# Moving the early x^T evacuation from ScalarE to VectorE, shifting the feature-maximum pass one pair earlier, and starting a second set of column products ahead of time

A Trainium2 kernel in raw Bass, reviewed for correctness before it was run.

## The reference

~~~python
import numpy as np
import jax
import jax.numpy as jnp
def _softmax(x, axis=-1):
    return jax.nn.softmax(x, axis=axis)
def _gelu(x):
    return jax.nn.gelu(x, approximate=True)
def _silu(x):
    return jax.nn.silu(x)
def _sigmoid(x):
    return jax.nn.sigmoid(x)
def _layernorm(x, axis=-1, eps=1e-05):
    m = jnp.mean(x, axis=axis, keepdims=True)
    v = jnp.var(x, axis=axis, keepdims=True)
    return (x - m) / jnp.sqrt(v + eps)
def _scatter_add(tgt, idx, src, axis=0):
    return tgt.at[idx].add(src)
def _segment_sum(src, seg, n):
    return jax.ops.segment_sum(src, seg, n)
kernel_name = 'mk_adj_resnorm_d1_adj_r2_cad4e9'
def setup_inputs(seed: int=0):
    np.random.seed(seed)
    _w = jnp.asarray
    def _rec_inputs():
        import jax
        import jax.numpy as jnp
        _gk = jax.random.key(seed)
        x = -0.0002928 + 1 * jax.random.normal(jax.random.fold_in(_gk, 1), (4096, 256), jnp.float32)
        _a = jax.random.bernoulli(jax.random.fold_in(_gk, 2), 0.000488281, (4096, 4096))
        _af = _a.astype(jnp.float32)
        adj = _af
        return (x, adj)
    x, adj = _rec_inputs()
    def _L0_gnn_setup():
        import jax, jax.numpy as jnp
        import numpy as np
        SIZE_U = 2048
        SIZE_V = 2048
        N = SIZE_U + SIZE_V
        C_IN = 256
        C_OUT = 256
        EDGE_P = 0.005
        LEAKY_SLOPE = 0.01
        def _xavier_uniform(key, shape):
            fan_in, fan_out = shape
            lim = float(np.sqrt(6.0 / (fan_in + fan_out)))
            return jax.random.uniform(key, shape, jnp.float32, minval=-lim, maxval=lim)
        key = jax.random.key(seed)
        k1, k2, k3, k4 = jax.random.split(key, 4)
        x = jax.random.normal(k1, (N, C_IN), jnp.float32)
        adj = (jax.random.uniform(k2, (N, N)) < EDGE_P).astype(jnp.float32)
        weightr = _xavier_uniform(k3, (C_IN, C_OUT))
        weightd = _xavier_uniform(k4, (C_IN, C_OUT))
        bias = jnp.zeros((C_OUT,), jnp.float32)
        return {'x': x, 'adj': adj, 'weightr': weightr, 'weightd': weightd, 'bias': bias}
    _L0_gnn_all = _L0_gnn_setup()
    _L0_gnn_in = {k: v for k, v in _L0_gnn_all.items() if k in ('weightr', 'weightd', 'bias')}
    del _L0_gnn_all
    return {'x': x, 'adj': adj, 'L0_gnn_weightr': _L0_gnn_in['weightr'], 'L0_gnn_weightd': _L0_gnn_in['weightd'], 'L0_gnn_bias': _L0_gnn_in['bias']}
def reference(x, adj, L0_gnn_weightr, L0_gnn_weightd, L0_gnn_bias):
    import jax
    import jax.numpy as jnp
    def _L0_gnn_ref(x, adj, weightr, weightd, bias):
        import jax, jax.numpy as jnp
        import numpy as np
        SIZE_U = 2048
        SIZE_V = 2048
        N = SIZE_U + SIZE_V
        C_IN = 256
        C_OUT = 256
        EDGE_P = 0.005
        LEAKY_SLOPE = 0.01
        def _xavier_uniform(key, shape):
            fan_in, fan_out = shape
            lim = float(np.sqrt(6.0 / (fan_in + fan_out)))
            return jax.random.uniform(key, shape, jnp.float32, minval=-lim, maxval=lim)
        A = adj + jnp.eye(N, dtype=adj.dtype)
        deg = A.sum(axis=1)
        dinv = jnp.where(deg > 0, jax.lax.rsqrt(deg), 0.0)
        A = A * dinv[:, None] * dinv[None, :]
        R = x[:SIZE_U] @ weightr
        D = x[SIZE_U:] @ weightd
        h = jnp.concatenate([R, D], axis=0)
        out = A @ h + bias
        return jax.nn.leaky_relu(out, negative_slope=LEAKY_SLOPE)
    x = _layernorm(x + _L0_gnn_ref(x, adj, L0_gnn_weightr, L0_gnn_weightd, L0_gnn_bias), axis=-1)
    return x
_drawn_inputs = setup_inputs
def setup_inputs(seed=0):
    import zlib
    import numpy as np
    out = dict(_drawn_inputs(seed))
    spreads = {'L0_gnn_bias': (0.0, 0.1)}
    factors = {}
    for name, (base, spread) in spreads.items():
        noise = np.random.default_rng([zlib.crc32(name.encode()), seed]).standard_normal(out[name].shape)
        drawn = base * np.exp(spread * noise) if base else spread * noise
        out[name] = jnp.asarray(drawn.astype(out[name].dtype))
    for name, factor in factors.items():
        out[name] = (out[name] * factor).astype(out[name].dtype)
    return out
~~~

## The kernel before

This version passed the check below.

Parts that the change does not touch are left out, as marked.

~~~python
import concourse.bass as bass
from concourse import mybir
from contextlib import ExitStack
N = 4096
C = 256
P = 128
TILES = N // P
HALF = TILES // 2
KC = C // P
GROUP = 4
GROUPS = TILES // GROUP
SLOPE = 0.01
EPS = 1e-5
Q = 4
LANES = P // Q
SIDES = 2
PAIRS = HALF // 2
SB = 8
NSB = TILES // SB
UNIT = SB * P
PARTS = 2
BANK = 512
MANTISSA = 23
TOP = 10
F16_MAX = 65000.0
TOP_MIN = 16.0
DEG_MAX = float(N + 1)
def tile_rows(c):
    return c // HALF, c % HALF // 2, c % 2
def split_path(nc, ctx, x, adj, wr, wd, bias, out, flag):
# ... lines 31 to 36 left out
    ALU = mybir.AluOpType
    ACT = mybir.ActivationFunctionType
    AX = mybir.AxisListType
    RMAX = bass.bass_isa.ReduceOp.max
    def sb(name, shape, dt=f32):
        return ctx.enter_context(nc.sbuf_tensor("s_" + name, shape, dt))
    def sem(name):
        return ctx.enter_context(nc.semaphore("s_" + name))
# ... lines 45 to 48 left out
    HELD = {(0, 1): 0, (2, 3): 0, (0, 3): 8, (0, 2): 16, (1, 2): 24, (1, 3): 32}
    DIAG = 40
    RING = {1: (48, 5), 2: (48, 3), 3: (16, 5)}
    SUMS = {0: 54, 1: 58, 2: 50}
    ident32 = store[:, 53, 0:2 * P].bitcast(f32)
    x_cols = store[:, 58:60, :].bitcast(f32)
    weights = store[:, 60:62, :].rearrange("p a b -> p (a b)").bitcast(f32).rearrange(
        "p (s k n) -> p s k n", s=2, k=KC)
# ... lines 57 to 60 left out
    GRANULES = TILES // 2 * Q
    X_UNITS = [24, 32, 26, 34, 28, 36, 30, 38]
    X_AFTER = {1: 1, 3: 2, 7: 3, 11: 4, 15: 5, 19: 6, 23: 7}
    LATE_ORDER = [NSB - 1] + list(range(NSB - 1))
    FIRST = 2
    EARLY = {pair: (2 * pair + 2, 2 * pair + 3) for pair in range(7)}
    LOOKERS = "adad"
# ... lines 68 to 86 left out
    banks = [ctx.enter_context(nc.psum_tensor(f"s_bank{k}", [P, BANK], f32)) for k in range(8)]
    COL_BANKS = banks[4:7]
    deg_bank = banks[7]
    w_ld = [sem(f"w_ld{k}") for k in range(2)]
    bias_ld = sem("bias_ld")
# ... lines 92 to 94 left out
    consts = sem("consts")
    xT_ps, xT_ok = sem("xT_ps"), sem("xT_ok")
    h_ps, h_ok = sem("h_ps"), sem("h_ok")
    hmax_ok = sem("hmax_ok")
    gmax_ok = sem("gmax_ok")
# ... lines 100 to 112 left out
    rows_ok = sem("rows_ok")
    cols_ok = sem("cols_ok")
    col_ps = sem("col_ps")
    scaled_ok = sem("scaled_ok")
    link = sem("link")
# ... lines 118 to 127 left out
    N_CONSTS = 3 + 2 * Q - 1
# ... lines 129 to 142 left out
    def sums(I, b):
        return store[:, SUMS[I] + b, :].bitcast(f32)
    def low(n, part=slice(None)):
        return raw[:, n % 4, part].bitcast(u16).rearrange("p (n t) -> p n t", t=2)[:, :, 0]
    def landed(n):
# ... lines 148 to 157 left out
    COLS = [(I, J, b) for J in range(1, NSB) for I in range(J) for b in range(SB // 2)]
    LAST = NSB - 1
    before = {n: max((m for m in range(n) if COLS[m][0] == COLS[n][0] and COLS[m][2] == COLS[n][2]), default=None)
              for n in range(len(COLS))}
    def rows_taken(I, b):
        return I * (SB // 2) + b + 1
    ENDS = [("row", b) for b in range(SB // 2)]
# ... lines 165 to 167 left out
    ENDS = [ENDS[k] for k in (0, 1, 4, 2, 5, 3)] + ENDS[6:]
    def end_tile(kind, k):
        return LAST * SB + 2 * k if kind == "row" else COLS[k][0] * SB + 2 * COLS[k][2]
    with nc.Block() as block:
        @block.sync
        def _(sp):
            def load_w(s, w):
                sp.dma_start(weights[:, s], w.rearrange("(k p) n -> p k n", p=P)).then_inc(w_ld[s], 16)
            x_v = x.rearrange("(s q g j r) n -> s q j g (r n)", s=SIDES, q=Q, g=PAIRS, j=LANES, r=2)
            def load_x(dst, ld, g, m):
                for q in range(Q):
                    sp.dma_start(dst[q * LANES:(q + 1) * LANES],
                                 x_v[g // PAIRS, q, :, g % PAIRS:g % PAIRS + m]).then_inc(ld, 16)
            def load_early(k):
                load_x(store[:, X_UNITS[k]:X_UNITS[k] + 2, :].bitcast(f32), x_ld[k], 2 * k, 2)
            load_early(0)
            load_w(0, wr)
            adj_v = adj.rearrange("(s a g u r) (t q w) -> s g a q u (r t) w", s=SIDES, a=Q, g=PAIRS, u=LANES, r=2,
                                  t=SIDES, q=Q)
            for n in range(GRANULES):
# ... lines 188 to 191 left out
                for q in range(Q):
                    sp.dma_start(raw[q * LANES:(q + 1) * LANES, n % 4, :].rearrange("p (m w) -> p m w", m=2 * SIDES),
                                 adj_v[pair // PAIRS, pair % PAIRS, a, q]).then_inc(raw_ld[n % 4], 16)
                if n in X_AFTER:
                    load_early(X_AFTER[n])
                if n == 6:
                    load_w(1, wd)
                    sp.dma_start(bias_rows[:, :], bias.partition_broadcast(P)).then_inc(bias_ld, 16)
            sp.wait_ge(conv_ok, GRANULES)
            for n in range(GRANULES - Q, GRANULES):
                sp.wait_ge(*looks(n))
            for I in LATE_ORDER:
                load_x(x_late[:, I * SB:(I + 1) * SB, :].rearrange("p (g r) n -> p g (r n)", r=2), xl_ld[I],
                       I * SB // 2, SB // 2)
            out_v = out.rearrange("(s q g j r) n -> s g q j (r n)", s=SIDES, q=Q, g=PAIRS, j=LANES, r=2)
            for k, end in enumerate(ENDS):
                s, g, _r = tile_rows(end_tile(*end))
                sp.wait_ge(y_ok, k + 1)
                for q in range(Q):
                    sp.dma_start(out_v[s, g, q], y_bufs[q * LANES:(q + 1) * LANES, k % 4, :]).then_inc(
                        stored[k % 4], 16)
            for k in range(4):
                sp.wait_ge(stored[k], 16 * Q * len(ENDS) // 4)
        @block.scalar
        def _(act):
            def look(n):
                act.wait_ge(conv_ok, n + 1)
                nc.scalar.activation(low(n), low(n), ACT.Copy, accum_out=low_bits[:, n:n + 1]).then_inc(chk_act, 1)
            TAKE_ROWS = {Q * ((I + 1) * SB // 2 + 1): I for I in range(LAST)}
            for n in range(GRANULES):
                pair, a = divmod(n, Q)
                if n in TAKE_ROWS:
                    I = TAKE_ROWS[n]
                    act.wait_ge(step_done, (I + 1) * SB)
                    if I == 1:
                        act.wait_ge(h_ps, 2 * PAIRS)
                    for b in range(SB // 2):
                        nc.scalar.copy(sums(I, b), banks[b][:, :]).then_inc(rows_ok, 1)
                if a == Q - 1 and pair >= 1:
                    for b in EARLY.get(pair, ()):
                        act.wait_ge(xT_ps, b + 1)
                        nc.scalar.copy(x_cols[:, b % 2, :], banks[4 + b % 2][:, :]).then_inc(xT_ok, 1)
                act.wait_ge(*landed(n))
                if n % 2 == 0 and n >= 4:
                    act.wait_ge(turned, n // 2 - 1)
                if a == 0 and pair >= 2:
                    act.wait_ge(deg_ps, pair - 1)
                for r in range(2):
                    i = nc.scalar.activation(conv[:, n // 2 % 2, a % 2, r, :],
                                             raw[:, n % 4, r * N // Q:(r + 1) * N // Q], ACT.Copy,
                                             accum_out=row_parts[:, (2 * pair + r) % 4, a:a + 1])
                i.then_inc(conv_ok, 1)
                if n >= 1 and looked_by(n - 1, "a"):
                    look(n - 1)
            if looked_by(GRANULES - 1, "a"):
                look(GRANULES - 1)
            def finish(k):
                act.wait_ge(shift_ok, k + 1)
                for v in range(2):
                    i = nc.scalar.activation(y_bufs[:, k % 4, v * C:(v + 1) * C], z_bufs[:, k % 4, v * C:(v + 1) * C],
                                             ACT.Identity, bias=stat(k, 20 + v), scale=stat(k, 18 + v))
                i.then_inc(y_ok, 1)
            for k in range(len(ENDS)):
                if k >= 4:
                    act.wait_ge(stored[k % 4], 16 * Q * (k // 4))
                finish(k)
        @block.tensor
        def _(pe):
            def turn_x(b):
                if b % 2 == 0:
                    pe.wait_ge(x_ld[b // 2], 16 * Q)
                if b >= 2:
                    pe.wait_ge(xT_ok, b - 1)
                for v in range(2):
                    for k in range(KC):
                        i = nc.tensor.transpose(banks[4 + b % 2][:, (v * KC + k) * P:(v * KC + k + 1) * P],
                                                x_early(b)[:, (v * KC + k) * P:(v * KC + k + 1) * P], ident32)
                i.then_inc(xT_ps, 1)
            def make_features(b):
                pe.wait_ge(w_ld[b // (HALF // 2)], 16)
                pe.wait_ge(xT_ok, b + 1)
                if b >= 1:
                    pe.wait_ge(h_ok, b)
                for v in range(2):
                    for k in range(KC):
                        i = nc.tensor.matmul(banks[6][:, v * C:(v + 1) * C],
                                             x_cols[:, b % 2, (v * KC + k) * P:(v * KC + k + 1) * P],
                                             weights[:, b // (HALF // 2), k, :], start=(k == 0), stop=(k == KC - 1))
                i.then_inc(h_ps, 1)
            pe.wait_ge(consts, 2)
            turn_x(0)
            for b in range(FIRST):
                if b + 1 < FIRST:
                    turn_x(b + 1)
                make_features(b)
            pe.wait_ge(consts, N_CONSTS)
            for b in EARLY[0]:
                turn_x(b)
            def multiply_columns(k, tiles):
                I, J, b = COLS[k]
                for v in range(2):
                    row = I * SB + 2 * b + v
                    for t in tiles:
                        for m in range(PARTS):
                            i = nc.tensor.matmul(COL_BANKS[k % 3][:, v * C:(v + 1) * C], chunk(row, t), part(t, m),
                                                 start=(v == 0 and t == J * SB and m == 0),
                                                 stop=(t == (J + 1) * SB - 1 and m == PARTS - 1),
                                                 skip_group_check=True)
                return i
            begun = 2 * SB - 2
            k_col = 0
            for pair in range(TILES // 2):
                pair_tiles = (2 * pair, 2 * pair + 1)
                I, e = divmod(2 * pair, SB)
                early = EARLY.get(pair)
                if early:
                    make_features(early[0])
                pe.wait_ge(conv_ok, Q * (pair + 1))
                if pair >= 1:
                    pe.wait_ge(deg_ok, pair)
                nc.tensor.matmul(deg_bank[:, pair * 2 * Q:(pair + 1) * 2 * Q], same_lane[:, :],
                                 row_parts[:, 2 * pair % 4:2 * pair % 4 + 2, :].rearrange("p c q -> p (c q)"),
                                 start=True, stop=True).then_inc(deg_ps, 1)
                if early:
                    make_features(early[1])
                if 2 * pair == begun:
                    pe.wait_ge(h_ok, 2 * PAIRS)
                    for k in range(len(COL_BANKS)):
                        multiply_columns(k, range(SB, begun))
                opened = False
                def multiply(row, t, last):
                    nonlocal opened
                    for k in range(PARTS):
                        i = nc.tensor.matmul(banks[row % SB // 2][:, row % 2 * C:(row % 2 + 1) * C],
                                             chunk(row, t), part(t, k), start=row // 2 == pair and not opened,
                                             stop=last and k == PARTS - 1, skip_group_check=True)
                        opened = opened or row // 2 == pair
                    return i
                pe.wait_ge(turned, 2 * (pair + 1))
                if I >= 1:
                    pe.wait_ge(rows_ok, rows_taken(I - 1, e // 2))
                for row in pair_tiles:
                    for t in range(2 * pair):
                        i = multiply(row, t, False)
                    if pair >= SB // 2:
                        i.then_inc(rows_done, 1)
                for b in EARLY.get(pair + 1, ()):
                    turn_x(b)
                for c in pair_tiles:
                    pe.wait_ge(parts_ok, c + 1)
                    for row in pair_tiles:
                        multiply(row, c, False)
                    for k in range(PARTS):
                        i = nc.tensor.matmul(banks[e // 2][:, c % 2 * C:(c % 2 + 1) * C], ident16[:, :], part(c, k),
                                             start=False, stop=c % SB == SB - 1 and k == PARTS - 1,
                                             skip_group_check=True)
                    for row in range(I * SB, 2 * pair):
                        i = multiply(row, c, c % SB == SB - 1)
                    i.then_inc(step_done, 1)
                while c % SB == SB - 1 and k_col < len(COLS) and COLS[k_col][1] == I:
                    if k_col >= 3 and COLS[k_col - 3][1] < LAST:
                        pe.wait_ge(cols_ok, k_col - 2)
                    elif k_col >= 3:
                        pe.wait_ge(z_ok, ENDS.index(("col", k_col - 3)) + 1)
                    multiply_columns(k_col, range(begun if k_col < len(COL_BANKS) else I * SB, (I + 1) * SB)).then_inc(
                        col_ps, 1)
                    k_col += 1
        @block.gpsimd
        def _(pool):
            nc.gpsimd.memset(ident32, 0.0)
            nc.gpsimd.memset(ident16[:, :], 0.0)
            nc.gpsimd.memset(half_neg, -0.5)
            nc.gpsimd.memset(same_lane[:, :], 0.0).then_inc(consts, 1)
            diagonals = [(ident32, 0), (ident16[:, :], 0)] + [(same_lane[:, :], d) for d in range(LANES - P, P, LANES)]
            for n, (m, d) in enumerate(diagonals):
                pool.wait_ge(consts, n + 1)
                nc.gpsimd.affine_select(out=m, in_=m, compare_op=ALU.not_equal, fill=1.0, base=-d,
                                        pattern=[[-1, P]], channel_multiplier=1).then_inc(consts, 1)
            pool.wait_ge(hmax_ok, 1)
            nc.gpsimd.partition_all_reduce(gmax, own_max, P, RMAX).then_inc(gmax_ok, 1)
            for pair in range(TILES // 2):
                both = slice(2 * pair, 2 * pair + 2)
                pool.wait_ge(deg_ok, pair + 1)
                nc.gpsimd.tensor_tensor(dinv[:, both], degs_cl(pair), half_neg, ALU.pow).then_inc(pow_ok, 1)
                if pair == 0:
                    pool.wait_ge(scale_ok, 1)
                if pair >= 2:
                    pool.wait_ge(parts_ok, 2 * pair - 2)
                pool.wait_ge(pow_ok, pair + 1)
                nc.gpsimd.tensor_tensor(up[:, 2 * pair % 4:2 * pair % 4 + 2], dinv[:, both], scales,
                                        ALU.mult).then_inc(up_ok, 1)
            pool.wait_ge(bad_ok, 1)
            nc.gpsimd.partition_all_reduce(bad_all, bad, P, RMAX).then_inc(bad_all_ok, 1)
            def add_x(k):
                t = end_tile(*ENDS[k])
                pool.wait_ge(xl_ld[t // SB], 16 * Q)
                pool.wait_ge(leaky_ok, k + 1)
                zk = z_bufs[:, k % 4, :]
                nc.gpsimd.tensor_tensor(zk, zk, x_late[:, t:t + 2, :].rearrange("p v n -> p (v n)"),
                                        ALU.add).then_inc(res_ok, 1)
            add_x(0)
            for k in range(len(ENDS)):
                if k + 1 < len(ENDS):
                    add_x(k + 1)
                pool.wait_ge(var_ok, k + 1)
# ... lines 397 to 401 left out
        def _(dve):
# ... lines 403 to 408 left out
            for q in range(Q):
                i = nc.vector.memset(own_quad[q * LANES:(q + 1) * LANES, q:q + 1], 1.0)
            then(i)
            def turn_half(pair, h, cols):
                src = conv[:, h].rearrange("p a r w -> p (a r w)").bitcast(u32).rearrange(
                    "p (a r J m) -> p r J a m", a=2, r=2, J=NSB)
                for J in cols:
                    for c in (2 * pair, 2 * pair + 1):
                        I, e = divmod(c, SB)
                        if J < I and e >= RING[I][1]:
                            dve.wait_ge(rows_done, c - RING[I][1] + 1 - SB)
                        elif J < I and I == 2:
                            dve.wait_ge(rows_done, (I - 1) * SB)
                        elif J < I and I == LAST or J > I and I == 2:
                            dve.wait_ge(col_ps, ready_after(c) + 1)
                        elif J > I and I == 1:
                            dve.wait_ge(xT_ps, SB // 2 * (pair - SB // 2 + 1))
                        elif J == I and I >= 1:
                            dve.wait_ge(step_done, I * SB)
                        dst = store[:, unit(c, J), :].bitcast(u32).rearrange(
                            "p (g a u) -> p a g u", a=Q, u=LANES)[:, 2 * h:2 * h + 2]
                        i = nc.vector.transpose(dst, src[:, c % 2, J].rearrange("p a (g u) -> p a g u", u=LANES))
                return i
            head = {}
            def begin_half(pair, h):
                dve.wait_ge(conv_ok, Q * pair + 2 * h + 2)
                for n in (Q * pair + 2 * h, Q * pair + 2 * h + 1):
                    if looked_by(n, "d"):
                        look(n)
            def turn_head(pair, halves, cols):
                for h in halves:
                    begin_half(pair, h)
                    turn_half(pair, h, cols)
                    head[pair, h] = cols
            def turn(pair, between=None):
                for h in range(2):
                    if (pair, h) not in head:
                        begin_half(pair, h)
                    if h == 1 and between:
                        between()
                    turn_half(pair, h, [J for J in range(NSB) if J not in head.get((pair, h), ())]).then_inc(turned, 1)
            def look(n):
                first, second = (low(n, slice(v * N // Q, (v + 1) * N // Q)) for v in range(2))
                nc.vector.tensor_tensor_reduce(out=first, in0=first, in1=second, scale=1.0, scalar=0.0, op0=ALU.add,
                                               op1=ALU.max, accum_out=low_bits[:, n:n + 1]).then_inc(chk_dve, 1)
            def ready_after(c):
                I, e = divmod(c, SB)
                return {2: e // 2, 3: SB // 2 + (e * I + I - 1) // 2}[I]
            def degrees(pair):
                dve.wait_ge(deg_ps, pair + 1)
                for r in range(2):
                    c = 2 * pair + r
                    i = nc.vector.tensor_tensor_reduce(out=quad_sums[r], in0=deg_bank[:, c * Q:(c + 1) * Q],
                                                       in1=own_quad[:, :], scale=1.0, scalar=1.0, op0=ALU.mult,
                                                       op1=ALU.add, accum_out=degs[:, c:c + 1])
                then(i)
                if pair >= 2:
                    dve.wait_ge(up_ok, pair - 1)
                nc.vector.tensor_scalar(degs_cl(pair), degs[:, 2 * pair:2 * pair + 2], 1.0, None,
                                        ALU.max).then_inc(deg_ok, 1)
            def make_parts(c):
                dve.wait_ge(up_ok, c // 2 + 1)
                if c % 2 == 1:
                    dve.wait_ge(parts_ok, c)
                f = up[:, c % 4:c % 4 + 1]
                then(nc.vector.tensor_scalar(part(c, 0), feats[:, c + 1, :], f, None, ALU.mult))
                nc.vector.scalar_tensor_tensor(part(c, 1), feats[:, c + 1, :], f, part(c, 0), ALU.mult,
                                               ALU.subtract).then_inc(parts_ok, 1)
            def keep_turned(b):
                dve.wait_ge(xT_ps, b + 1)
                nc.vector.tensor_copy(x_cols[:, b % 2, :], banks[4 + b % 2][:, :]).then_inc(xT_ok, 1)
            def keep_product(b):
                dve.wait_ge(h_ps, b + 1)
                nc.vector.tensor_copy(products(b), banks[6][:, :]).then_inc(h_ok, 1)
            def largest(b):
                dve.wait_ge(h_ok, b + 1)
                return nc.vector.tensor_reduce(hmax[:, b:b + 1], feats[:, 2 * b + 1:2 * b + 3, :], AX.XY, ALU.max,
                                               apply_absolute_value=True)
            for b in range(FIRST):
                keep_turned(b)
            for b in range(FIRST):
                keep_product(b)
                i = largest(b)
            then(i)
            nc.vector.tensor_reduce(own_max, hmax[:, 0:FIRST], AX.X, ALU.max).then_inc(hmax_ok, 1)
            turned_to = 0
            AHEAD = {1: range(PAIRS, 3 * PAIRS // 2), 2: range(3 * PAIRS // 2, 2 * PAIRS)}
            dve.wait_ge(gmax_ok, 1)
            then(nc.vector.tensor_scalar(ebits, gmax, 2.0 ** -100, None, ALU.max))
            then(nc.vector.tensor_scalar(ebits.bitcast(i32), ebits.bitcast(i32), 0x7F800000, None, ALU.bitwise_and))
            nc.vector.tensor_scalar(unscale.bitcast(i32), ebits.bitcast(i32), float(-(TOP << MANTISSA)), None, ALU.add)
            for r in range(2):
                i = nc.vector.tensor_scalar(scales[:, r:r + 1].bitcast(i32), ebits.bitcast(i32), -1.0,
                                            float((254 + TOP) << MANTISSA), ALU.mult, ALU.add)
            i.then_inc(scale_ok, 1)
            def add_columns(n):
                I, J, b = COLS[n]
                dve.wait_ge(col_ps, n + 1)
                if before[n] is None:
                    dve.wait_ge(rows_ok, rows_taken(I, b))
                else:
                    dve.wait_ge(cols_ok, before[n] + 1)
                nc.vector.tensor_tensor(sums(I, b), COL_BANKS[n % 3][:, :], sums(I, b), ALU.add).then_inc(cols_ok, 1)
            def scale_sums(n):
                I, b = divmod(n, SB // 2)
                dve.wait_ge(bias_ld, 16)
                if I == LAST - 1:
                    dve.wait_ge(rows_ok, rows_taken(I, b))
                else:
                    dve.wait_ge(cols_ok, before[COLS.index((I, LAST, b))] + 1)
                for v in range(2):
                    t = I * SB + 2 * b + v
                    half = sums(I, b)[:, v * C:(v + 1) * C]
                    i = nc.vector.scalar_tensor_tensor(half, half, down[:, t:t + 1], bias_rows[:, :],
                                                       ALU.mult, ALU.add)
                i.then_inc(scaled_ok, 1)
            SCALE_SUMS = {12: (0, 1, 2, 3), 13: (4, 5, 6, 7), 14: (8, 9), 15: (10, 11)}
            for pair in range(TILES // 2):
                I, e = divmod(2 * pair, SB)
                if pair == 0:
                    for b in EARLY[pair]:
                        keep_turned(b)
                def mid():
                    degrees(pair)
                    if pair in EARLY:
                        keep_product(EARLY[pair][0])
                if turned_to <= pair:
                    turn(turned_to, between=mid)
                    turned_to += 1
                else:
                    mid()
                if FIRST <= pair < PAIRS:
                    largest(pair)
                for c in (2 * pair, 2 * pair + 1):
                    make_parts(c)
                if pair in EARLY:
                    keep_product(EARLY[pair][1])
                for b in SCALE_SUMS.get(pair, ()):
                    scale_sums(b)
                if I >= 2 and turned_to < (I + 1) * SB // 2 and turned_to == pair + 1:
                    turn(turned_to)
                    turned_to += 1
                if e < SB - 2:
                    continue
                down_I = slice(I * SB, (I + 1) * SB)
                then(nc.vector.tensor_scalar(down[:, down_I], dinv[:, down_I], unscale, None, ALU.mult))
                if I == LAST:
                    break
                if I == 0:
                    turn_head(turned_to, (0,), (0, 2, 3))
                else:
                    for b in AHEAD[I]:
                        largest(b)
                    if I == 1:
                        turn_head(turned_to, (0, 1), (0, 1))
                for n in range(len(COLS)):
                    if COLS[n][1] == I:
                        add_columns(n)
                        nxt = 2 * turned_to + 1
                        if nxt - c - 1 < RING[I + 1][1] and ready_after(nxt) <= n:
                            turn(turned_to)
                            turned_to += 1
            for n in range(GRANULES - Q, GRANULES):
                dve.wait_ge(*looks(n))
            nc.vector.tensor_reduce(own_max, low_bits[:, :], AX.X, ALU.max)
            then(nc.vector.tensor_scalar(good[:, :], degs[:, :], 1.0, None, ALU.is_ge))
            then(nc.vector.scalar_tensor_tensor(good[:, :], degs[:, :], DEG_MAX, good[:, :], ALU.is_le, ALU.mult))
            then(nc.vector.tensor_reduce(ebits, good[:, :], AX.X, ALU.min))
            then(nc.vector.tensor_scalar(ebits, ebits, 1.0, None, ALU.is_lt))
            then(nc.vector.scalar_tensor_tensor(bad, own_max, 0.0, ebits, ALU.is_gt, ALU.max))
            then(nc.vector.tensor_reduce(own_max, hmax[:, :], AX.X, ALU.max))
            then(nc.vector.tensor_scalar(ebits, own_max, scales[:, 0:1], F16_MAX, ALU.mult, ALU.is_gt))
# ... lines 581 to 584 left out
            def ending_in(k):
                kind, n = ENDS[k]
                t = end_tile(kind, n)
                if kind == "col":
                    dve.wait_ge(col_ps, n + 1)
                if k >= 4:
                    dve.wait_ge(y_ok, k - 3)
                for v in range(2):
                    half = slice(v * C, (v + 1) * C)
                    if kind == "row":
                        bank, rest = banks[n][:, half], bias_rows[:, :]
                    else:
                        bank, rest = COL_BANKS[n % 3][:, half], sums(COLS[n][0], COLS[n][2])[:, half]
                    i = nc.vector.scalar_tensor_tensor(z_bufs[:, k % 4, half], bank, down[:, t + v:t + v + 1], rest,
                                                       ALU.mult, ALU.add)
# ... lines 600 to 603 left out
            def ending_norm(k):
# ... lines 605 to 611 left out
                mv = stat(k, 12, 4).rearrange("p (v t) -> p v t", t=2)
                nc.vector.tensor_scalar(stat(k, 22, 2), mv[:, :, 0], -1.0, None, ALU.mult)
                nc.vector.tensor_scalar(stat(k, 16, 2), mv[:, :, 1], EPS, None, ALU.add).then_inc(var_ok, 1)
            dve.wait_ge(step_done, TILES)
            dve.wait_ge(scaled_ok, LAST * SB // 2)
            ending_in(0)
            for k in range(len(ENDS)):
                late = k >= len(ENDS) - 3
                if late:
                    ending_norm(k)
                if k + 1 < len(ENDS):
                    ending_in(k + 1)
                if not late:
# ... lines 625 to 627 left out
def dense_path(nc, ctx, x, adj, wr, wd, bias, out):
    f32 = mybir.dt.float32
    ALU = mybir.AluOpType
    ACT = mybir.ActivationFunctionType
    AX = mybir.AxisListType
    def sb(name, shape):
        return ctx.enter_context(nc.sbuf_tensor("g_" + name, shape, f32))
    def pb(name, shape):
        return ctx.enter_context(nc.psum_tensor("g_" + name, shape, f32))
    def sem(name):
        return ctx.enter_context(nc.semaphore("g_" + name))
    adj_rows = [sb(f"adj_rows{u}", [P, N]) for u in range(2)]
    x_rows = [sb(f"x_rows{u}", [P, C]) for u in range(2)]
    x_cols = [sb(f"x_cols{u}", [P, KC * P]) for u in range(2)]
    adj_cols = [sb(f"adj_cols{u}", [P, GROUP * P]) for u in range(2)]
    weights = sb("weights", [P, 2, KC, C])
# ... lines 644 to 673 left out
    LINKS_A = 3
    LINKS_B = 6
    with nc.Block() as block:
# ... lines 677 to 696 left out
        @block.scalar
        def _(act):
            with act.Fori(0, TILES // 2) as pair:
                i = pair * 2
                for u in range(2):
                    act.wait_ge(a_xT_ps, i + u + 1)
                    nc.scalar.copy(x_cols[u][:, :], cols_ps[u][:, 0:KC * P]).then_inc(a_xT, 1)
            with act.Fori(0, TILES // 2) as pair:
                i = pair * 2
                for u in range(2):
                    for g in range(GROUPS):
                        act.wait_ge(b_T_ps, (i + u) * GROUPS + g + 1)
                        nc.scalar.copy(adj_cols[g % 2][:, :], cols_ps[g % 2][:, :]).then_inc(b_T, 1)
        @block.tensor
        def _(pe):
            pe.wait_ge(ident_ok, 3)
            pe.wait_ge(const_ld, 48)
            for s in range(2):
                with pe.Fori(s * HALF // 2, (s + 1) * HALF // 2) as pair:
                    i = pair * 2
                    for u in range(2):
                        pe.wait_ge(a_ld[u], i * 16 + 32)
                        for k in range(KC):
                            t = nc.tensor.transpose(cols_ps[u][:, k * P:(k + 1) * P],
                                                    x_rows[u][:, k * P:(k + 1) * P], ident[:, :])
                        t.then_inc(a_xT_ps, 1)
                        pe.wait_ge(a_xT, i + u + 1)
                        for k in range(KC):
                            m = nc.tensor.matmul(prod_ps[u][:, :], x_cols[u][:, k * P:(k + 1) * P],
                                                 weights[:, s, k, :], start=(k == 0), stop=(k == KC - 1))
                        m.then_inc(a_prod, 1)
            pe.wait_ge(a_feat, TILES)
            def transposes(u, g):
                for j in range(GROUP):
# ... lines 731 to 733 left out
                t.then_inc(b_T_ps, 1)
            with pe.Fori(0, TILES // 2) as pair:
                i = pair * 2
                for u in range(2):
                    pe.wait_ge(b_ld[u], i * 16 + 32)
                    transposes(u, 0)
                    for g in range(GROUPS):
                        if g + 1 < GROUPS:
                            transposes(u, g + 1)
                        pe.wait_ge(b_T, (i + u) * GROUPS + g + 1)
                        for j in range(GROUP):
                            c = g * GROUP + j
# ... lines 746 to 771 left out
        def _(dve):
            with dve.Fori(0, TILES // 2) as pair:
                i = pair * 2
                for u in range(2):
# ... lines 776 to 788 left out
                    nc.vector.tensor_scalar(feats[:, bass.ds(t, 1), :], prod_ps[u][:, :], dinv[:, bass.ds(t, 1)],
                                            None, ALU.mult).then_inc(a_feat, 1)
            dve.wait_ge(const_ld, 48)
            with dve.Fori(0, TILES // 2) as pair:
                i = pair * 2
                for u in range(2):
# ... lines 795 to 810 left out
                    link(nc.vector.tensor_tensor(stats[:, 8:9], stats[:, 1:2], stats[:, 4:5], ALU.subtract))
                    nc.vector.tensor_scalar(stats[:, 9:10], stats[:, 6:7], 0.5, None, ALU.mult)
                    nc.vector.tensor_scalar(stats[:, 11:12], stats[:, 7:8], 1.0 / C, EPS, ALU.mult, ALU.add)
                    link(nc.vector.tensor_tensor(stats[:, 10:11], stats[:, 8:9], stats[:, 8:9], ALU.mult))
# ... lines 815 to 819 left out
def program(nc, x, adj, wr, wd, bias, out):
    with ExitStack() as ctx:
        flag = ctx.enter_context(nc.sbuf_tensor("flag", [P, 1], mybir.dt.int32))
# ... lines 823 to 827 left out
_INS = ['x', 'adj', 'L0_gnn_weightr', 'L0_gnn_weightd', 'L0_gnn_bias']
def kernel(**inputs):
# ... lines 830 to 835 left out
    for name in _INS:
        a = _np.ascontiguousarray(inputs[name])
        arrays[f"in_{name}_dram"] = a
        args.append(nc.dram_tensor(f"in_{name}_dram", a.shape, _mybir.dt.from_np(a.dtype), kind="ExternalInput").ap())
    args.append(nc.dram_tensor("out_0_dram", (N, C), _mybir.dt.float32, kind="ExternalOutput").ap())
# ... lines 841 to 844 left out
~~~

## The change

The change takes the copies of the turned x tiles out of ScalarE's conversion loop. VectorE now makes them between the two halves of the adjacency turn in pairs 1 to 6. The feature-maximum reduction moves from the head of a pair to the tail of the pair before it, off the path to `make_parts`. TensorE also starts column products 4, 5 and 6 at pair 9 over the tiles already available, as it already did for 0, 1 and 2 at pair 7, which shortens the burst at the end of super-block 2.

~~~diff
--- before.py
+++ after.py
@@ -226,12 +226,8 @@
                     if I == 1:
                         act.wait_ge(h_ps, 2 * PAIRS)
                     for b in range(SB // 2):
                         nc.scalar.copy(sums(I, b), banks[b][:, :]).then_inc(rows_ok, 1)
-                if a == Q - 1 and pair >= 1:
-                    for b in EARLY.get(pair, ()):
-                        act.wait_ge(xT_ps, b + 1)
-                        nc.scalar.copy(x_cols[:, b % 2, :], banks[4 + b % 2][:, :]).then_inc(xT_ok, 1)
                 act.wait_ge(*landed(n))
                 if n % 2 == 0 and n >= 4:
                     act.wait_ge(turned, n // 2 - 1)
                 if a == 0 and pair >= 2:
@@ -297,9 +293,10 @@
                                                  start=(v == 0 and t == J * SB and m == 0),
                                                  stop=(t == (J + 1) * SB - 1 and m == PARTS - 1),
                                                  skip_group_check=True)
                 return i
-            begun = 2 * SB - 2
+            BEGIN = {SB - 1: (0, 1, 2), SB + 1: (4, 5, 6)}
+            begun = {k: 2 * pair for pair, ks in BEGIN.items() for k in ks}
             k_col = 0
             for pair in range(TILES // 2):
                 pair_tiles = (2 * pair, 2 * pair + 1)
                 I, e = divmod(2 * pair, SB)
@@ -313,12 +310,14 @@
                                  row_parts[:, 2 * pair % 4:2 * pair % 4 + 2, :].rearrange("p c q -> p (c q)"),
                                  start=True, stop=True).then_inc(deg_ps, 1)
                 if early:
                     make_features(early[1])
-                if 2 * pair == begun:
-                    pe.wait_ge(h_ok, 2 * PAIRS)
-                    for k in range(len(COL_BANKS)):
-                        multiply_columns(k, range(SB, begun))
+                for k in BEGIN.get(pair, ()):
+                    if k < len(COL_BANKS):
+                        pe.wait_ge(h_ok, 2 * PAIRS)
+                    else:
+                        pe.wait_ge(cols_ok, k - 2)
+                    multiply_columns(k, range(I * SB, 2 * pair))
                 opened = False
                 def multiply(row, t, last):
                     nonlocal opened
                     for k in range(PARTS):
@@ -352,10 +351,9 @@
                     if k_col >= 3 and COLS[k_col - 3][1] < LAST:
                         pe.wait_ge(cols_ok, k_col - 2)
                     elif k_col >= 3:
                         pe.wait_ge(z_ok, ENDS.index(("col", k_col - 3)) + 1)
-                    multiply_columns(k_col, range(begun if k_col < len(COL_BANKS) else I * SB, (I + 1) * SB)).then_inc(
-                        col_ps, 1)
+                    multiply_columns(k_col, range(begun.get(k_col, I * SB), (I + 1) * SB)).then_inc(col_ps, 1)
                     k_col += 1
         @block.gpsimd
         def _(pool):
             nc.gpsimd.memset(ident32, 0.0)
@@ -439,14 +437,16 @@
                 for h in halves:
                     begin_half(pair, h)
                     turn_half(pair, h, cols)
                     head[pair, h] = cols
-            def turn(pair, between=None):
+            def turn(pair, after_first=None, before_second=None):
                 for h in range(2):
+                    if h == 1 and after_first:
+                        after_first()
                     if (pair, h) not in head:
                         begin_half(pair, h)
-                    if h == 1 and between:
-                        between()
+                    if h == 1 and before_second:
+                        before_second()
                     turn_half(pair, h, [J for J in range(NSB) if J not in head.get((pair, h), ())]).then_inc(turned, 1)
             def look(n):
                 first, second = (low(n, slice(v * N // Q, (v + 1) * N // Q)) for v in range(2))
                 nc.vector.tensor_tensor_reduce(out=first, in0=first, in1=second, scale=1.0, scalar=0.0, op0=ALU.add,
@@ -531,19 +531,22 @@
                 def mid():
                     degrees(pair)
                     if pair in EARLY:
                         keep_product(EARLY[pair][0])
+                def keep_early():
+                    for b in EARLY.get(pair, ()) if pair else ():
+                        keep_turned(b)
                 if turned_to <= pair:
-                    turn(turned_to, between=mid)
+                    turn(turned_to, after_first=keep_early, before_second=mid)
                     turned_to += 1
                 else:
                     mid()
-                if FIRST <= pair < PAIRS:
-                    largest(pair)
                 for c in (2 * pair, 2 * pair + 1):
                     make_parts(c)
                 if pair in EARLY:
                     keep_product(EARLY[pair][1])
+                if FIRST <= pair + 1 < PAIRS:
+                    largest(pair + 1)
                 for b in SCALE_SUMS.get(pair, ()):
                     scale_sums(b)
                 if I >= 2 and turned_to < (I + 1) * SB // 2 and turned_to == pair + 1:
                     turn(turned_to)
~~~

## The check

The check is the build for the chip, then a run in the instruction-level simulator with its race detector on. The run must end, and the outputs must be finite and agree with the reference within bounds. The ways it can end:

A. it passes
B. a data race: two accesses to the same memory (SBUF, PSUM or DRAM) that nothing orders, a PSUM bank conflict among them
C. a semaphore race: a wait that different increments can meet, or an increment or clear that is not ordered with a wait and can change what the wait sees
D. deadlock or hang: instructions wait on each other for ever, whether the build finds the cycle, the simulator stops, or the run times out
E. NaN or inf turns up in an output or on the way
F. wrong values: finite, but they differ from the reference by more than the check allows
G. a read of memory that was never written or still holds another tile's data, or an access out of bounds
H. the build refuses the kernel: no space, an operand or instruction that the hardware rules do not allow, or a check of the builder such as low-precision accumulation
I. the chip stops the program with an error

## The review, before the run

**Does every early copy still happen?** `keep_early` runs only inside `turn(...)`, so a pair in `EARLY` (1..6) that took the `else: mid()` branch would lose two `xT_ok` increments and hang TensorE.
- `turned_to` equals `pair` for pairs 0..7. The end of pair 3 calls only `turn_head(4, ...)`, which does not advance it. `I >= 2` blocks the run-ahead turn before pair 8.
- The first run-ahead is `turn(8)` right after `add_columns(0)`, after pair 7.
- Pair 0 keeps its explicit `keep_turned`, and `if pair else ()` avoids a repeat.
- `xT_ok` therefore gets 2+2+12 = 16 increments, now all from VectorE.

**Circular waits (least trusted place).** At pair p, VectorE waits in `keep_early` for `xT_ps` 2p+3 and 2p+4.
- TensorE issues those `turn_x` calls in pair p-1, after `turned` 2p and the off-diagonal products and before the `parts_ok` waits. They need `xT_ok` 2p+1 and 2p+2, which come from VectorE's pair p-1.
- They need `x_ld[p+1]`, queued after granule 4p-1. That granule's raw slot was last used by granule 4p-5, which VectorE handled in pair p-2.
- For p = 5, TensorE also waits for `rows_ok` 1. ScalarE gives it at n = 20 after `step_done` 8, which is already met.
- `make_features(2p+2)` then waits for `xT_ok` 2p+3, which `keep_early` posts before `mid` waits for `deg_ps` p+1 and `h_ps` 2p+3. No cycle.

**`x_cols` reuse.** `keep_turned(b)` overwrites the buffer read by `make_features(b-2)`. TensorE issues that before `turn_x(b)`, and matmuls complete in order, so `dve.wait_ge(xT_ps, b + 1)` covers it. ScalarE relied on the same wait.

**Units 58 to 61.** ScalarE later writes `sums(1, b)` over `x_cols`, now written by VectorE. The chain is `xT_ok`, then TensorE, then `act.wait_ge(h_ps, 2 * PAIRS)`. Safe.

**ScalarE without its `xT_ps` waits.** `conv` is guarded by `turned`, `row_parts` by `deg_ps`, and the bank 0..3 copies by `step_done`. Nothing leaned on the removed waits.

**Banks 4 and 5.** TensorE rewrites a bank only after `pe.wait_ge(xT_ok, b - 1)`. At pair 7, `h_ok` 16 implies that every turned tile and product has left banks 4..6.

**`largest(pair + 1)`.**
- Calls at pairs 1..6 cover b = 2..7, and `AHEAD` still covers 8..15.
- Its `h_ok` need is p+2, while 2p+4 products are kept by then.
- It reads `feats` slots 2p+3 and 2p+4. `make_parts` writes tile c from slot c+1, and the `feats` indexing suggests that the parts reuse slot c. The pair's `make_parts` calls have then touched slots only up to 2p+2, so the maximum precedes any overwrite.

**Columns 4, 5, 6 at pair 9.** Here `I = 2`, so the early range is 16..17 and the rest is 18..23, with no gap or overlap.
- Their banks are `COL_BANKS[1]`, `[2]` and `[0]`, last used by columns 1, 2 and 3. The waits `cols_ok` 2, 3, 4 mean exactly that `add_columns(1)`, `(2)`, `(3)` finished.
- VectorE posts all four at the end of pair 7, before the parts that TensorE needs in pair 8. No hang.
- Parts 16 and 17 were awaited in pair 8. Units 16..21 hold rows 0..5 and are refilled only behind `col_ps`, which still increments only on completion.
- `start` fires once, at v = 0, t = 16, m = 0. As the Trainium skill's PSUM page states, this clears the flags of the whole bank, so v = 1 overwrites first and then adds. No other matmul uses these banks until pair 11, so the partial sums survive.
- Columns 0..2 keep 8..13 then 14..15. Column 3 and columns 7 onward keep the full range through `begun.get(k_col, I * SB)`.

**Numerics and build.** Accumulation order within each output is unchanged, and both copies are fp32 to fp32. All visible `between` and `begun` users are updated. No memory or semaphore is added. Some helper lines are not shown, which leaves a small remainder.

A 92%, B 2%, C 1%, D 2%, E 0.5%, F 1.5%, G 0.5%, H 0.5%, I 0%.

Forecast: A

## The result

The version passed the check.

## Which parts matter

Each of these was run through the same check:

- the change without its part at lines 230 to 233 (from `if a == Q - 1 and pair >= 1:`) of the kernel before: failed with a data race ("PsumBankConflict: PSUM bank conflict (core 0): Activation READ(s_bank4) and the earlier DVE READ(s_bank4) both use PSUM bank 4, partitions 0-31, and nothing orders them: the earlier instruction is DVE instruction #61 and engine Activation is only synchronized with DVE instructions through #45. Two engines may not access one 2048-byte PSUM bank within the same 32-partition quadrant at the same time, reads included and whether or not their bytes overlap (here partitions 0-127 on DVE and 0-127 on Activation): the bank is one single-ported RAM per partition ")

## Why

**Moving the copies is one edit in two places.** VectorE gains `keep_early`, and ScalarE loses the block at `if a == Q - 1 and pair >= 1:`. The run without that removal decides this point. It failed with `PsumBankConflict` on `s_bank4`, `Activation READ(s_bank4)` against `DVE READ(s_bank4)`.

Both copies read `banks[4 + b % 2][:, :]`, and the wait directly in front of each is for `xT_ps` at `b + 1`. That orders each reader after TensorE's transpose but does not order the two readers with each other. The message counts reads against reads. With both blocks present, `xT_ok` would also have gained twelve extra increments. The run stopped at the bank conflict, so the effect of those is not run.

With the block gone, ScalarE's PSUM reads in the code shown of `split_path` are `banks[b]` with b in 0..3, so VectorE has no ScalarE partner in banks 4 and 5.

**Counts on `xT_ok`.** VectorE makes 2 copies before the loop, 2 in pair 0 and 2 in each of pairs 1..6, which is 16. `keep_early` sits only on the `turned_to <= pair` branch. `turned_to` equals `pair` through pair 7, because `turn_head` does not advance it and the first run-ahead is `turn(8)` after pair 7. Had a pair in 1..6 taken the `else` branch, TensorE would have waited for ever in `make_features` (not run).

**No cycle in the new order.** In code order TensorE issues `turn_x` for `EARLY.get(pair + 1, ())` in the pair before. VectorE then copies in `after_first`, and only afterwards runs `mid`, which waits for `deg_ps` and `h_ps`. `make_features(early[0])` precedes the degree matmul on TensorE and needs the first of those copies. If `keep_early` came after `mid`, TensorE would wait for a copy that stands behind VectorE's own wait for TensorE (not run).

**Reuse of `x_cols` and of banks 4 and 5.** `make_features(b - 2)` precedes `turn_x(b)` on TensorE, so `xT_ps` at `b + 1` covers the overwrite of `x_cols`. `pe.wait_ge(xT_ok, b - 1)` covers the bank.

**Early start of columns 4, 5 and 6.** They use `COL_BANKS[1]`, `[2]` and `[0]`, last read by `add_columns(1)`, `(2)` and `(3)`. `pe.wait_ge(cols_ok, k - 2)` waits for 2, 3 and 4, which is exactly those. One less would name the reader of another bank, although TensorE has by then also waited in pair 8 for `parts_ok` counts that VectorE raises after all four `add_columns` in code order (not run).

Each product starts with tiles 16 and 17 and is finished by `range(begun.get(k_col, I * SB), (I + 1) * SB)`, which is 18..23. `start` falls on v = 0, t = 16, m = 0 alone. The turned tiles and features end with b = 15 before pair 7, and column 7 comes after column 6, so nothing else starts a group in these banks between pairs 9 and 11. Another start there would clear the written flags of the whole bank, as the Trainium skill's PSUM page states, and the partial sums would be overwritten (not run).

**`largest(pair + 1)`.** It covers b = 2..7 as before and needs `h_ok` p + 2 when 2p + 4 products are kept. It reads `feats` slots 2p + 3 and 2p + 4, above those that the pair's `make_parts` reads.

**Not settled.** The definitions of `part`, `feats`, `unit` and `chunk` and the raw-slot waits are among the lines left out, so the storage arguments rest partly on inference. No run isolates the early columns or the moved maximum.

## On a chip

The pass does not show whether the change saves time: VectorE now carries twelve more fp32 copies out of PSUM, and no timing is shown. Columns 4 to 6 also depend on the written flags lasting from pair 9 to pair 11; the PSUM page says that only TensorE instructions change them, so the code gives no reason to expect a difference, but no chip run is shown.

## The review in hindsight

The forecast was right. The deciding steps were the count "`xT_ok` therefore gets 2+2+12 = 16 increments, now all from VectorE", the order of `keep_early` before `mid`, and the match of `cols_ok` 2, 3, 4 to the last readers of the three banks.

The run with a part left out bears on a point that the review only touched. It asked whether ScalarE leaned on the removed waits, and answered that correctly. It did not say that the removal is itself required, because two engines waiting for the same `xT_ps` value are unordered with each other on banks 4 and 5. Its note that ScalarE copies banks 0..3 comes close, but the bank-by-bank separation of ScalarE from VectorE was not stated.

Some closures rest on lines left out, these two among them. That the parts reuse `feats` slot c was marked as an inference. The raw-slot step in the deadlock check depends on waits among the omitted lines. Neither turned out to matter.

## What to carry to other kernels

When a PSUM copy moves from one engine to another, check that the old copy is gone: two readers that wait for the same producer count are not ordered with each other by that wait, and the run above shows that unordered reads of one bank by two engines are already a conflict. Recount every semaphore that the copy raises, and place the new copy in code order against the new engine's own waits. When an accumulation is begun early and finished later, check that its bank's last reader is awaited and that no other group starts in that bank in between.
